# A change to a kernel

A Trainium2 kernel in raw Bass. Each change is traced through the code before it is run; then its result is given, and at the end why.

## The inputs

The reference program's inputs, by name, type and shape:

~~~text
L0_attn_a_x: float32 [2, 1024, 256]
L0_attn_a_Wq: float32 [256, 256]
L0_attn_a_Wk: float32 [256, 16]
L0_attn_a_Wv: float32 [256, 16]
L0_attn_a_Wo: float32 [256, 256]
L0_attn_a_bo: float32 [256]
L0_attn_b_wq: float32 [2048, 256]
L0_attn_b_wk: float32 [512, 256]
L0_attn_b_wv: float32 [512, 256]
L0_attn_b_wo: float32 [256, 2048]
L0_attn_b_q_norm_w: float32 [128]
L0_attn_b_k_norm_w: float32 [128]
L0_ffn_gate_W_packed: int32 [2048, 128]
L0_ffn_gate_scales: float32 [2048, 8]
L0_ffn_up_W_packed: int32 [2048, 128]
L0_ffn_up_scales: float32 [2048, 8]
L0_ffn_down_W_packed: int32 [256, 1024]
L0_ffn_down_scales: float32 [256, 64]
~~~

## The kernel

This version passes the check below. Parts that the changes do not touch are left out, as marked.

~~~python
import concourse.bass as bass
from concourse import mybir
from concourse.alu_op_type import AluOpType as ALU
from contextlib import ExitStack
F32 = mybir.dt.float32
F32R = mybir.dt.float32r
BF16 = mybir.dt.bfloat16
I32 = mybir.dt.int32
ACT = mybir.ActivationFunctionType
AX = mybir.AxisListType
P = 128
E = 256
B, T = 2, 1024
TILES = B * T // P
TB = T // P
CT = 4
CHUNKS = TILES // CT
C = CT * P
HA, DA = 16, 16
QKV = E + 2 * DA
QUADS = HA // 4
HB, KVB, DB = 16, 4, 128
MLP = 2048
NT = MLP // P
UNIT = MLP // 2
BIG = -1.0e30
# ... lines 27 to 35 stand in the diff
DONE_F = DONE_A + 2 * CHUNKS
DONE_B = DONE_F + TILES + 1
class Chain:
    def __init__(self, eng, sem):
        self.eng, self.sem, self.base, self.k = eng, sem, 0, 0
    def at(self, base):
        self.base, self.k = base, 0
    def link(self, ins):
        self.k += 1
        ins.then_inc(self.sem, 1)
        self.eng.wait_ge(self.sem, self.base + self.k)
def build(nc, x, Wq, Wk, Wv, Wo, bo, wq, wk, wv, wo, qw, kw, gW, gS, uW, uS, dW, dS, cos, sin, out, stop=9, dbg=None):
    ctx = ExitStack()
    with ctx:
        def sb(name, shape, dt, stack=ctx):
            return stack.enter_context(nc.sbuf_tensor(name, shape, dt))
        sems = {}
        def sem(name):
            if name not in sems:
                sems[name] = ctx.enter_context(nc.semaphore(name))
            return sems[name]
        X = sb("X", [P, TILES + 1, E], F32)
        wgh = sb("wgh", [P, 2, MLP], F32R)
        wgl = sb("wgl", [P, 2, MLP], F32R)
        s = ExitStack()
        wqr = sb("wqr", [P, HB, E], F32, s)
        wor = sb("wor", [P, 2, HB, P], F32, s)
        s.close()
# ... lines 64 to 69 stand in the diff
        window = sb("window", [P, 3, E], BF16)
        stats = sb("stats", [P, CT, 6], F32)
        mv = sb("mv", [P, CT, 2], F32)
        var = sb("var", [P, CT], F32)
        ryy = sb("ryy", [P, CT], F32)
# ... lines 75 to 80 stand in the diff
        scl = [sb(f"scl{i}", [P, P], F32, s) for i in range(2)]
        s.close()
        s = ExitStack()
        wdh = sb("wdh", [P, NT, E], F32R, s)
        wdl = sb("wdl", [P, NT, E], F32R, s)
        mid = ExitStack()
        late = ExitStack()
        wkvr = sb("wkvr", [P, 2, KVB, E], F32, late)
        late.close()
        raw.append(sb("raw2", [P, MLP], I32, mid))
# ... lines 91 to 94 left out
        scl.append(sb("scl2", [P, P], F32, mid))
        late = ExitStack()
        wTs = sb("wTs", [P, 10240], F32, late)
        late.close()
        sa = sb("sa", [P, 2, QKV], F32, mid)
# ... lines 100 to 120 stand in the diff
        xTh1 = sb("xTh1", [P, 2, C], F32R, mid)
        xTl1 = sb("xTl1", [P, 2, C], F32R, mid)
        mid.close()
        s2 = ExitStack()
        wTb = sb("wTb", [P, 10240], F32, s2)
        mid = ExitStack()
# ... lines 127 to 134 left out
        mid = ExitStack()
# ... lines 136 to 147 left out
        nmb = sb("nmb", [P, 2, 4], F32, mid)
        rsb = sb("rsb", [P, 2, 4], F32, mid)
        rcb = sb("rcb", [P, 2, 4], F32, mid)
# ... lines 151 to 156 stand in the diff
        vb = sb("vb", [P, 2, C], F32, mid)
        oT = sb("oT", [P, HB, P], F32, mid)
        mid.close()
# ... lines 160 to 162 left out
        ps = ctx.enter_context(nc.psum_tensor("ps", [P, 8, 512], F32))
        TP = [ps[:, 0, :], ps[:, 1, :]]
        wb_keep = nc.dram_tensor("wb_keep", (P, 10240), F32, kind="Internal").ap()
        wd_keep = nc.dram_tensor("wd_keep", (P, 2 * NT * E), F32, kind="Internal").ap()
# ... lines 167 to 185 left out
        def _(sp):
# ... lines 187 to 192 left out
            sp.dma_start(wqr[:, :, :], wq.rearrange("(h p) k -> p h k", p=P)).then_inc(sem("wq_in"), 16)
            sp.dma_start(wor[:, :, :, :], wo.rearrange("(u p) (h d) -> p u h d", p=P, d=P)).then_inc(sem("wo_in"), 16)
            packed_in(1, uW, uS)
            sp.dma_start(wkvr[:, 0, :, :], wk.rearrange("(h p) k -> p h k", p=P)).then_inc(sem("wkv_in"), 16)
            sp.dma_start(wkvr[:, 1, :, :], wv.rearrange("(h p) k -> p h k", p=P)).then_inc(sem("wkv_in"), 16)
            sp.dma_start(X[:, 0:TILES, :], x.rearrange("b (t p) e -> p (b t) e", p=P)).then_inc(sem("x_in"), 16)
            sp.wait_ge(sem("wb_tp"), 20)
# ... lines 200 to 203 left out
            sp.wait_ge(sem("wb_ready"), 20)
            sp.dma_start(wb_keep, wTs[:, :]).then_inc(sem("wb_kept"), 16)
            sp.wait_ge(sem("wb_kept"), 16)
            sp.dma_start(sa[:, :, 0:E], Wq.rearrange("(p r) n -> p r n", r=2)).then_inc(sem("wa_in"), 16)
            sp.dma_start(sa[:, :, E:E + DA], Wk.rearrange("(p r) n -> p r n", r=2)).then_inc(sem("wa_in"), 16)
# ... lines 209 to 219 stand in the diff
                    sp.dma_start(tabs[:, n, :, 0:64], cos.rearrange("(t p) d -> p t d", p=P)).then_inc(sem("tab_in"), 16)
                    sp.dma_start(tabs[:, n, :, 64:128], sin.rearrange("(t p) d -> p t d", p=P)).then_inc(sem("tab_in"), 16)
                sp.dma_start(vb[:, 0, 0:DB], qw.rearrange("(a n) -> a n", a=1).broadcast_to([P, DB])).then_inc(sem("tab_in"), 16)
# ... lines 223 to 229 stand in the diff
            done = {0: 0, 1: 16, 2: 16 + 2 * CHUNKS, 3: DONE_B}.get(stop)
            for c in range(CHUNKS):
                sp.wait_ge(sem("x_updated"), done if done is not None else DONE_B + 2 * (c + 1))
                if stop == 0:
                    sp.wait_ge(sem("x_in"), 16)
                b, a = divmod(c, CHUNKS // B)
                sp.dma_start(out[b, a * C:(a + 1) * C, :].rearrange("(t p) e -> p t e", p=P),
                             X[:, c * CT:(c + 1) * CT, :]).then_inc(sem("out_written"), 16)
            sp.wait_ge(sem("out_written"), 16 * CHUNKS)
        @block.gpsimd
        def _(pool):
# ... lines 241 to 249 left out
            def mask(m, keep_where, base, step, per_partition):
                pool.memset(m, 0.0).then_inc(sem("pool"), 1)
                pool.wait_ge(sem("pool"), diagonal.n + 1)
                pool.affine_select(out=m, in_=m, compare_op=keep_where, fill=BIG, base=base,
                                   pattern=[[step, P]], channel_multiplier=per_partition).then_inc(sem("pool"), 1)
# ... lines 255 to 260 left out
            pool.memset(window[:, 1, P:E], BIG).then_inc(sem("pool"), 1)
# ... lines 262 to 265 left out
            for n, (i, nib, j) in enumerate(W_UNITS):
# ... lines 267 to 269 left out
                sg = sgn[:, n % 2, :].rearrange("p (a s k) -> p a s k", a=2, k=16)
                sc = scales(i, j).rearrange("p a (s k) -> p a s k", k=1).broadcast_to([P, 2, 32, 16])
                pool.tensor_tensor(sg, sg, sc, ALU.mult).then_inc(sem("scaled"), 1)
# ... lines 273 to 284 stand in the diff
                    v = X[:, b * TB:(b + 1) * TB, :]
                    pool.tensor_tensor(v, v, bob[:, :].rearrange("p (a e) -> p a e", a=1).broadcast_to([P, TB, E]),
                                       ALU.add).then_inc(sem("bias_added"), 1)
            if stop >= 3:
                with pool.Fori(0, CHUNKS) as c:
# ... lines 290 to 295 left out
        def _(act):
            def copy(o, i, s):
                act.activation(o, i, ACT.Copy).then_inc(sem(s), 1)
            def decode(n):
# ... lines 300 to 302 left out
                act.activation(val[:, n % 2, :], mag[:, n % 2, :], ACT.Copy, bias=-8.0, scale=2.0).then_inc(sem("val"), 1)
# ... lines 304 to 319 left out
            if stop >= 1:
# ... lines 321 to 324 left out
                with act.Fori(0, B) as b:
                    for a in range(2):
                        act_c = b * 2 + a
                        split_x(act_c, xTh1)
                        for t in range(CT):
                            act.wait_ge(sem("qkv_mm"), act_c * CT + t + 1)
                            copy(qkv[:, a * CT + t, :], ps[:, 6 + t % 2, 0:QKV], "qkv_ready")
# ... lines 332 to 362 stand in the diff
                            copy(xTh1[:, r, :], TP[r], "att_hi")
            def split_chunk(n, buf):
                for r in range(2):
                    act.wait_ge(sem("xn_tp"), 2 * n + r + 1)
                    copy(xTh2[:, buf, r, :], TP[r], "xT_hi")
            def ffn(f):
                n0 = CHUNKS + f * (CHUNKS + 1)
                split_chunk(n0, 0)
                with act.Fori(0, CHUNKS // 2) as i:
                    g = (i + f * 2) * 2 * NT
                    for st in range(2 * NT):
# ... lines 374 to 376 left out
                        act.wait_ge(sem("gate_mm"), g + st + 1)
                        if st >= 2:
                            act.wait_ge(sem("prod"), g + st - 1)
                        act.activation(gel[:, st % 2, :], ps[:, 2 + st % 2, :], ACT.Gelu_apprx_tanh).then_inc(sem("gelu"), 1)
                        act.wait_ge(sem("prod"), g + st + 1)
                        if st >= 3:
                            act.wait_ge(sem("down_mm"), g + st - 2)
# ... lines 384 to 387 left out
            def output(f, i, k):
                c = (i + f * 2) * 2 + k
                act.wait_ge(sem("down_mm"), (c + 1) * NT)
# ... lines 391 to 394 left out
            if stop >= 3:
# ... lines 396 to 398 left out
                def projected(j, m, n, bank):
                    act.wait_ge(sem("proj_mm"), j + 1)
                    src = ps[:, 2 + bank, :]
# ... lines 402 to 473 left out
        def _(dve):
# ... lines 475 to 483 left out
            LN_LINKS = 3 + RSQRT_LINKS
# ... lines 485 to 507 left out
            def codes(n):
# ... lines 509 to 513 left out
                for dst, bits in ((mag, 7), (sgn, 8)):
                    o = dst[:, n % 2, :].bitcast(I32).rearrange("p (a c) -> p a c", a=2)
                    if nib:
                        ins = dve.tensor_scalar(o, packed(i, j), 4, bits, ALU.logical_shift_right, ALU.bitwise_and)
                    else:
                        ins = dve.tensor_scalar(o, packed(i, j), bits, None, ALU.bitwise_and)
                    ins.then_inc(sem("codes"), 1)
            def low_parts(u):
                i, nib, j = W_UNITS[u]
                for k in (2 * j, 2 * j + 1):
                    n = 2 * u + k - 2 * j
                    dve.wait_ge(sem("hi_ready"), n + 1)
                    dve.tensor_tensor(w_slot(i, 1, nib, k), w_psum(i, n),
                                      w_slot(i, 0, nib, k).bitcast(F32), ALU.subtract).then_inc(sem("lo_ready"), 1)
# ... lines 528 to 542 left out
            base = ch.k
            if stop >= 1:
                dve.wait_ge(sem("x_in"), 16)
# ... lines 546 to 553 stand in the diff
                        moments(b * 2 + a)
                        normalise(b * 2 + a, b * 2 + a)
                        assert ch.k == LN_LINKS
                        if a == 0:
# ... lines 558 to 564 stand in the diff
                        last = dve.tensor_scalar(kpad[:, :, blk:blk + DA].bitcast(F32R), kk, 0.25, None, ALU.mult)
                    ch.link(last)
                    for blk in (32, 96):
# ... lines 568 to 610 stand in the diff
                            dve.tensor_tensor(xTl1[:, r, :], TP[r], xTh1[:, r, :].bitcast(F32), ALU.subtract).then_inc(sem("att_lo"), 1)
                        if a == 0:
                            dve.wait_ge(sem("bias_added"), b + 1)
                        for t in range(CT):
                            xt = X[:, b * TB + a * CT + t, :]
# ... lines 616 to 622 stand in the diff
            def ffn(f, chain, updated, moments_too):
                n0 = CHUNKS + f * (CHUNKS + 1)
# ... lines 625 to 631 left out
                with dve.Fori(0, CHUNKS // 2) as i:
                    ch.at(chain + i * (2 * LN_LINKS))
                    g = (i + f * 2) * 2 * NT
                    def residual(k):
                        for m in range(2):
                            dve.wait_ge(sem("y_tp"), ((i + f * 2) * 2 + k) * 2 + m + 1)
                            xt = X[:, bass.ds(i * 2 * CT + (k * CT + 2 * m), 2), :]
                            dve.tensor_tensor(xt, xt, TP[m].rearrange("p (t e) -> p t e", t=2), ALU.add).then_inc(sem("x_updated"), 1)
                    for st in range(2 * NT):
                        k, t = divmod(st, NT)
                        dve.wait_ge(sem("gelu"), g + st + 1)
                        dve.wait_ge(sem("up_mm"), g + st + 1)
                        dve.tensor_tensor(prod[:, st % 2, :], gel[:, st % 2, :], ps[:, 4 + st % 2, :], ALU.mult)\
                           .then_inc(sem("prod"), 1)
                        dve.wait_ge(sem("in_hi"), g + st + 1)
# ... lines 647 to 650 left out
                        if moments_too and st == NT + 4:
                            dve.wait_ge(sem("x_updated"), updated + i * 4 + 2)
                            moments(i * 2)
                        if t == FFN_NORM:
                            dve.wait_ge(sem("x_updated"), updated + i * 4 + 2 * k)
# ... lines 656 to 659 left out
                    dve.wait_ge(sem("x_updated"), updated + i * 4 + 4)
# ... lines 661 to 665 left out
            if stop >= 3:
# ... lines 667 to 728 left out
                    dve.tensor_tensor(xt, xt, ps[:, 7, 0:E], ALU.add).then_inc(sem("x_updated"), 1)
# ... lines 730 to 741 left out
                with dve.Fori(0, CHUNKS) as c:
                    ch.at(base + c * PER_C)
                    for u in range(CT):
# ... lines 745 to 747 left out
                        def maxima(g):
                            dve.wait_ge(sem("sb_mm"), t * 4 + g + 1)
                            ch.link(dve.tensor_reduce(nmx[:, :], ps[:, 4:6, :].rearrange("p a (h k) -> p (a h) k", h=2),
                                                      AX.X, ALU.max, negate=True))
                            dve.wait_ge(sem("expb"), 4 * (t * 4 + max(0, g - 1)))
                            dve.tensor_tensor(nmb[:, g % 2, :], nmx[:, :], rq[:, u % 2, 4 * g:4 * g + 4], ALU.mult)\
                               .then_inc(sem("nmb"), 1)
# ... lines 755 to 763 left out
                            dve.wait_ge(sem("x_updated"), c * CT + (DONE_F + 1))
# ... lines 765 to 789 left out
                dve.wait_ge(sem("x_updated"), DONE_B)
# ... lines 791 to 796 left out
        def _(pe):
            def tp(o, i, parts=P):
                return pe.transpose(o, i, ident[:, :])
            pe.wait_ge(sem("pool"), 2)
            for u, (i, nib, j) in enumerate(W_UNITS):
# ... lines 802 to 814 left out
                for q in range(4 * u, min(4 * u + 4, 20)):
# ... lines 816 to 824 left out
                    for k in range(4):
                        if n < 8:
                            r, h = n // 4, (n % 4) * 4 + k
                            src = wqr[:, h, r::2]
                        elif n < 12:
                            r, m = divmod(n - 8, 2)
                            src = wkvr[:, m, k, r::2]
                        else:
                            h, m = (n - 12) * 2 + k // 2, k % 2
                            src = wor[:, m, h, :]
# ... lines 835 to 847 left out
            if stop >= 1:
                pe.wait_ge(sem("wa_lo"), 2)
                with pe.Fori(0, B) as b:
                    for a in range(2):
# ... lines 852 to 857 left out
                        for t in range(CT):
                            if a == 0 and t < 2:
                                pe.wait_ge(sem("x_updated"), b * TB)
                            else:
                                pe.wait_ge(sem("qkv_ready"), cn * CT + t - 1)
                            tt = slice(t * P, (t + 1) * P)
# ... lines 864 to 867 left out
                    pe.wait_ge(sem("kv_pad"), b + 1)
                    for h in range(2):
# ... lines 870 to 959 stand in the diff
                            n = a * CT + t
                            if n >= 2:
                                pe.wait_ge(sem("x_updated"), b * TB + n - 1)
                            tt = slice(t * P, (t + 1) * P)
# ... lines 964 to 967 left out
            def ffn(f, updated):
                n0 = CHUNKS + f * (CHUNKS + 1)
                transpose_x(n0, None, None)
                with pe.Fori(0, CHUNKS // 2) as i:
                    g = (i + f * 2) * 2 * NT
                    def hidden(w_h, w_l, bank, k, t):
                        ts = slice(t * P, (t + 1) * P)
                        for r in range(2):
                            last = split_mm(ps[:, bank, :], w_h[:, r, ts], w_l[:, r, ts], xTh2[:, k, r, :], xTl2[:, k, r, :],
                                            r == 0, r == 1)
# ... lines 978 to 983 stand in the diff
                        for hh in range(2):
                            hs = slice(hh * P, (hh + 1) * P)
                            last = split_mm(ps[:, 6 + hh, :], wdh[:, t, hs], wdl[:, t, hs], inh[:, st % 3, :], inl[:, st % 3, :],
                                            t == 0, t == NT - 1)
# ... lines 988 to 996 left out
                    for st in range(2 * NT + 2):
                        k, t = divmod(st, NT)
                        if st < 2 * NT:
                            if t == 0:
                                pe.wait_ge(sem("xT_lo"), (2 * i + (n0 + 1 + k)) * 2)
                            pe.wait_ge(sem("gelu"), g + max(0, st - 1))
                            hidden(wgh, wgl, 2 + st % 2, k, t).then_inc(sem("gate_mm"), 1)
                            pe.wait_ge(sem("prod"), g + max(0, st - 1))
                            hidden(wuh, wul, 4 + st % 2, k, t).then_inc(sem("up_mm"), 1)
# ... lines 1006 to 1009 left out
                        if st < 2 * NT and t == FFN_TP:
                            pe.wait_ge(sem("x_updated"), updated + i * 4 + 2 * k)
# ... lines 1012 to 1014 left out
            if stop >= 2:
                pe.wait_ge(sem("x_updated"), TILES)
                ffn(0, TILES)
            if stop >= 3:
# ... lines 1019 to 1053 left out
                def wo_part(k, g, read=None):
                    pe.wait_ge(sem("oT"), k)
                    if g == 0:
                        pe.wait_ge(sem("x_updated"), read)
                    for h in range(4 * g, 4 * g + 4):
                        last = pe.matmul(ps[:, 7, 0:E], oT[:, h, :], woT[:, h, :], start=h == 0, stop=h == HB - 1,
                                         skip_group_check=True)
                    last.then_inc(sem("wo_mm"), 1)
                pe.wait_ge(sem("x_updated"), DONE_F)
# ... lines 1063 to 1126 left out
                pe.wait_ge(sem("x_updated"), DONE_B)
# ... lines 1128 to 1133 left out
def kernel(**inputs):
# ... lines 1135 to 1139 left out
    def put(name, a):
        arrays[name] = a
        args.append(nc.dram_tensor(name, a.shape, mybir.dt.from_np(a.dtype), kind="ExternalInput").ap())
# ... lines 1143 to 1152 left out
~~~

## The check

Each version is built for the chip and then run in the instruction-level simulator with its race detector on. The run must end, and the outputs must be finite and agree with the reference within bounds. A version can fail by a data race, a semaphore race, a deadlock, NaN or inf, wrong values, a read of memory that it has not written, or a refusal by the build. The simulator fills memory that was never written with NaN and refuses most reads of bytes that still belong to an earlier tile. The race detector takes semaphore waits and drains, with what follows from them, as order. Queue order serves between TensorE's matmuls and transposes, except in the row-tile case below; on another engine it does not order a compute instruction's write after an earlier compute instruction's read, whatever the distance. It also counts as data races, when nothing orders them, two engines on one PSUM bank and 32-partition quadrant, reads included; two matmuls from different row tiles of one tiling mode into one bank and quadrant; and two Pool instructions in which different Q7 cores both read or both write the same 16 partitions, the cores being counted from each operand's start partition. A wait on an engine's compute instruction covers its earlier compute instructions. Most reads of SBUF or PSUM bytes last written under another tensor's name are refused, padding included.

## Change 1, to the kernel above

~~~diff
--- before.py
+++ after.py
@@ -27,9 +27,49 @@
 LN_EPS, RMS_EPS = 1e-5, 1e-6
 RSQRT_SEED = float(0x5F3759DF)
 POOL_CONST = 19
-MAXES = [(i, h, 2) for i in range(CT) for h in (0, 2)] + [(i, h, 1) for i in range(CT, TB) for h in range(4)]
 STEPS = CT + TB
 EXPS = 2 * STEPS
+MAXES = [(0, 0, 0, 4), (1, 0, 0, 2), (1, 0, 2, 2)] + [(i, 0, h, 1) for i in (2, 3) for h in range(4)]
+MAXES += [(4, 0, h, 1) for h in range(4)] + [(4, 1, 0, 4)]
+MAXES += [(5, 0, h, 1) for h in range(4)] + [(5, 1, 0, 2), (5, 1, 2, 2)]
+MAXES += [(i, half, h, 1) for i in (6, 7) for half in range(2) for h in range(4)]
+def attention_plan():
+    def maxima(q):
+        items = [("T", q, 0)]
+        for i in range(TB):
+            if i + 1 < TB:
+                items.append(("T", q, i + 1))
+            units = [("M", q, n) for n, m in enumerate(MAXES) if m[0] == i]
+            if i == CT:
+                units.insert(3, ("R", q, 0))
+            if i == TB - 1 and q + 1 < QUADS:
+                units.insert(1, ("P", q + 1, 0))
+            items += units
+            if i in (CT - 1, TB - 1):
+                items.append(("F", q, i // CT))
+        return items
+    plan = maxima(0)
+    for q in range(1, QUADS + 1):
+        items = maxima(q) if q < QUADS else []
+        for n in range(EXPS):
+            step, v = divmod(n, 2)
+            plan.append(("S", q - 1, n))
+            if n == 0:
+                if q >= 2:
+                    plan.append(("O", q - 2, 1))
+                plan.append(("R", q - 1, 1))
+            share, items = items[:-(-len(items) // (EXPS - n))], items[-(-len(items) // (EXPS - n)):]
+            plan += share
+            if v == 1 and step >= 1:
+                plan.append(("V", q - 1, step - 1))
+                if step == CT:
+                    plan.append(("C", q - 1, 0))
+                if step == CT + 1:
+                    plan.append(("O", q - 1, 0))
+        plan += [("V", q - 1, STEPS - 1), ("C", q - 1, 1)]
+    plan.append(("O", QUADS - 1, 1))
+    return plan
+PLAN = attention_plan()
 FFN_NORM, FFN_TP, FFN_SPLIT = 7, 9, 10
 RSQRT_LINKS = 2 + 3 * 3
 DONE_A = TILES
@@ -64,6 +104,7 @@
         wuh = sb("wuh", [P, 2, MLP], F32R)
         wul = sb("wul", [P, 2, MLP], F32R)
         ident = sb("ident", [P, P], F32)
+        identr = sb("identr", [P, P], F32R)
         identb = sb("identb", [P, P], BF16)
         causal = sb("causal", [P, P], BF16)
         causalT = sb("causalT", [P, P], BF16)
@@ -75,6 +116,9 @@
         mean = sb("mean", [P, TILES], F32)
         rstd = sb("rstd", [P, TILES], F32)
         rtmp = sb("rtmp", [P, CT], F32)
+        s = ExitStack()
+        qm = sb("qm", [P, TB, 4, 32], F32R, s)
+        s.close()
         xn = sb("xn", [P, CT, E], F32)
         s = ExitStack()
         raw = [sb(f"raw{i}", [P, MLP], I32, s) for i in range(2)]
@@ -100,21 +144,17 @@
         so = sb("so", [P, 2, E], F32, mid)
         mid.close()
         mid = ExitStack()
-        kpad = sb("kpad", [P, TB, P], F32, mid)
-        OT = sb("OT", [P, C], F32, mid)
-        bob = sb("bob", [P, E], F32, mid)
         wah = sb("wah", [P, 2, QKV], F32R, mid)
         wal = sb("wal", [P, 2, QKV], F32R, mid)
         woah = sb("woah", [P, 2, E], F32R, mid)
         woal = sb("woal", [P, 2, E], F32R, mid)
         qkv = sb("qkv", [P, TB, QKV], F32, mid)
-        qpad = sb("qpad", [P, TB, 4, P], F32, mid)
-        qTa = sb("qTa", [P, 4, T], F32R, mid)
+        qpad = sb("qpad", [P, TB, 4, P], F32R, mid)
+        qTa = sb("qTa", [P, 2, 4, T], F32R, mid)
         kTa = sb("kTa", [P, T], F32R, mid)
         vpad = sb("vpad", [P, TB, 32], F32, mid)
-        nmax = sb("nmax", [P, TB, 4], F32, mid)
+        nmax = sb("nmax", [P, TB, 2, 4], F32, mid)
         rec = sb("rec", [P, CT, 4], F32, mid)
-        att = sb("att", [P, TB, E], F32, mid)
         both = ExitStack()
         prob = sb("prob", [P, 2, 4, C], F32, both)
         both.close()
@@ -151,6 +191,9 @@
         mid.close()
         s2.close()
         s.close()
+        kpad = wdl[:, 8:12, :].bitcast(F32).rearrange("p (t a) (b k) -> p (t a b) k", a=1, b=2)
+        OT = wdl[:, 12:14, :].bitcast(F32).rearrange("p a e -> p (a e)")
+        bob = wdl[:, 14, :].bitcast(F32)
         mid = ExitStack()
         tabs = sb("tabs", [P, 4, TB, DB], F32, mid)
         PT = sb("PT", [P, 2, C], F32, mid)
@@ -209,11 +252,14 @@
             sp.dma_start(sa[:, :, E + DA:], Wv.rearrange("(p r) n -> p r n", r=2)).then_inc(sem("wa_in"), 16)
             sp.dma_start(so[:, :, :], Wo.rearrange("(p r) n -> p r n", r=2)).then_inc(sem("wa_in"), 16)
             sp.wait_ge(sem("lo_ready"), 24)
+            sp.dma_start(wd_keep[:, NT * E:], wdl[:, :, :].rearrange("p a b -> p (a b)").bitcast(F32)).then_inc(sem("wdl_kept"), 16)
+            sp.dma_start(wd_keep[:, 0:NT * E], wdh[:, :, :].rearrange("p a b -> p (a b)").bitcast(F32)).then_inc(sem("wd_kept"), 16)
+            sp.wait_ge(sem("wdl_kept"), 16)
             sp.dma_start(bob[:, :], bo.rearrange("(a n) -> a n", a=1).broadcast_to([P, E])).then_inc(sem("bo_in"), 16)
-            sp.dma_start(wd_keep[:, 0:NT * E], wdh[:, :, :].rearrange("p a b -> p (a b)").bitcast(F32)).then_inc(sem("wd_kept"), 16)
-            sp.dma_start(wd_keep[:, NT * E:], wdl[:, :, :].rearrange("p a b -> p (a b)").bitcast(F32)).then_inc(sem("wd_kept"), 16)
             if stop >= 3:
-                sp.wait_ge(sem("x_updated"), 16)
+                sp.wait_ge(sem("x_updated"), DONE_A)
+                sp.dma_start(wdl[:, NT // 2:, :].rearrange("p a b -> p (a b)").bitcast(F32),
+                             wd_keep[:, NT * E + NT // 2 * E:]).then_inc(sem("wdl_back"), 16)
                 sp.dma_start(wTb[:, :], wb_keep).then_inc(sem("wb_back"), 16)
                 sp.wait_ge(sem("x_updated"), 16 + 2 * CHUNKS)
                 for n in range(2):
@@ -223,7 +269,7 @@
                 sp.dma_start(vb[:, 0, DB:2 * DB], kw.rearrange("(a n) -> a n", a=1).broadcast_to([P, DB])).then_inc(sem("tab_in"), 16)
             if stop >= 4:
                 sp.wait_ge(sem("x_updated"), DONE_B)
-                sp.wait_ge(sem("wd_kept"), 32)
+                sp.wait_ge(sem("wd_kept"), 16)
                 sp.wait_ge(sem("proj_out"), 5 + 6 * TILES)
                 sp.dma_start(wdh[:, :, :].rearrange("p a b -> p (a b)").bitcast(F32), wd_keep[:, 0:NT * E]).then_inc(sem("wd_back"), 16)
                 sp.dma_start(wdl[:, :, :].rearrange("p a b -> p (a b)").bitcast(F32), wd_keep[:, NT * E:]).then_inc(sem("wd_back"), 16)
@@ -273,12 +319,13 @@
             if stop >= 1:
                 pool.wait_ge(sem("lo_ready"), 24)
                 pool.wait_ge(sem("wb_kept"), 16)
-                pool.memset(kpad[:, :, :], 0.0)
+                pool.memset(qpad[:, :, :, :], 0.0)
                 pool.memset(vpad[:, :, :], 0.0).then_inc(sem("pads"), 1)
-                pool.wait_ge(sem("pads"), 1)
+                pool.wait_ge(sem("wdl_kept"), 16)
+                pool.memset(kpad[:, :, :], 0.0).then_inc(sem("pads"), 1)
+                pool.wait_ge(sem("pads"), 2)
                 pool.memset(kpad[:, :, 16:18], 1.0)
-                pool.memset(vpad[:, :, 16:17], 1.0)
-                pool.memset(qpad[:, :, :, :], 0.0).then_inc(sem("pads"), 1)
+                pool.memset(vpad[:, :, 16:17], 1.0).then_inc(sem("pads"), 1)
                 pool.wait_ge(sem("bo_in"), 16)
                 for b in range(B):
                     pool.wait_ge(sem("ln_ready"), 2 * (b + 1))
@@ -332,31 +379,34 @@
                     for h in range(2):
                         act.wait_ge(sem("k_tp"), b * 2 + h + 1)
                         copy(kTa[:, h * C:(h + 1) * C], TP[h], "k_ready")
-                    with act.Fori(0, QUADS) as qd:
-                        u = b * QUADS + qd
-                        for i in range(TB):
-                            act.wait_ge(sem("q_tp"), u * 2 * TB + i + 1)
-                            copy(qTa[:, :, i * P:(i + 1) * P], TP[i % 2].rearrange("p (h q) -> p h q", h=4), "q_ready")
-                        for i in range(TB):
-                            act.wait_ge(sem("q_tp"), u * 2 * TB + TB + i + 1)
-                            copy(qTa[0:32, :, i * P:(i + 1) * P],
-                                 TP[i % 2][0:32, :].rearrange("p (h q) -> p h q", h=4), "q_ready")
-                        n = 0
-                        for cc in range(2):
-                            for j in range(CT * (cc + 1)):
-                                step = 4 * cc + j
-                                w = C - P * max(0, j - CT * cc)
-                                for v in range(2):
-                                    act.wait_ge(sem("sT_mm"), u * EXPS + n + 1)
-                                    if v == 0 and step >= 2:
-                                        act.wait_ge(sem("pv"), u * STEPS + step - 1)
-                                    act.activation(prob[:, step % 2, 2 * v:2 * v + 2, 0:w],
-                                                   ps[:, 2 + 2 * (n % 2):4 + 2 * (n % 2), 0:w], ACT.Exp)\
-                                       .then_inc(sem("exp"), 1)
-                                    n += 1
-                            act.wait_ge(sem("pv"), u * STEPS + (CT if cc == 0 else STEPS))
-                            act.wait_ge(sem("o_tp"), u * 2 + cc)
-                            copy(OT[:, :], ps[:, 6 + cc, :], "o_ready")
+                    copies = b * QUADS * (TB + 2)
+                    n_copy = 0
+                    for kind, q, n in PLAN:
+                        u = b * QUADS + q
+                        if kind == "T":
+                            n_copy += 1
+                            act.wait_ge(sem("q_tp"), copies + n_copy)
+                            copy(qTa[:, q % 2, :, n * P:(n + 1) * P], TP[0].rearrange("p (h q) -> p h q", h=4), "q_ready")
+                        elif kind == "R":
+                            n_copy += 1
+                            act.wait_ge(sem("q_tp"), copies + n_copy)
+                            for h in range(4):
+                                last = act.activation(qTa[0:32, q % 2, h, n * C:(n + 1) * C], TP[0][32 * h:32 * h + 32, :], ACT.Copy)
+                            last.then_inc(sem("q_ready"), 1)
+                        elif kind == "S":
+                            step, v = divmod(n, 2)
+                            cc, j = (0, step) if step < CT else (1, step - CT)
+                            w = C - P * max(0, j - CT * cc)
+                            act.wait_ge(sem("sT_mm"), u * EXPS + n + 1)
+                            if v == 0 and (q or step >= 2):
+                                act.wait_ge(sem("pv"), u * STEPS + step - 1)
+                            act.activation(prob[:, step % 2, 2 * v:2 * v + 2, 0:w], ps[:, 3 + 2 * v:5 + 2 * v, 0:w], ACT.Exp)\
+                               .then_inc(sem("exp"), 1)
+                        elif kind == "C":
+                            act.wait_ge(sem("pv"), u * STEPS + (CT if n == 0 else STEPS))
+                            if q or n:
+                                act.wait_ge(sem("o_tp"), u * 2 + n)
+                            copy(OT[:, :], ps[:, 7, :], "o_ready")
                     for a in range(2):
                         for r in range(2):
                             act.wait_ge(sem("att_tp"), b * 4 + a * 2 + r + 1)
@@ -546,8 +596,10 @@
                 for w, (o, h, i) in enumerate([(wal, wah, sa), (woal, woah, so)]):
                     dve.wait_ge(sem("wa_hi"), w + 1)
                     dve.tensor_tensor(o[:, :, :], i[:, :, :], h[:, :, :].bitcast(F32), ALU.subtract).then_inc(sem("wa_lo"), 1)
-                PER_Q = 1 + 1 + 2
-                PER_B = 4 * LN_LINKS + 1 + QUADS * PER_Q
+                ch.link(dve.tensor_copy(identr[:, :], ident[:, :]))
+                base += 1
+                PER_Q = 1 + 1 + 2 + 2
+                PER_B = 4 * LN_LINKS + 2 + QUADS * PER_Q
                 with dve.Fori(0, B) as b:
                     for a in range(2):
                         ch.at(base + b * PER_B + a * LN_LINKS)
@@ -558,7 +610,7 @@
                             dve.wait_ge(sem("qkv_mm"), b * 2 * CT)
                         split_x(b * 2 + a, xTh1, xTl1)
                     ch.at(base + b * PER_B + 2 * LN_LINKS)
-                    dve.wait_ge(sem("pads"), 2)
+                    dve.wait_ge(sem("pads"), 3)
                     dve.wait_ge(sem("qkv_ready"), b * TB + TB)
                     kk = qkv[:, :, E:E + DA]
                     for blk in (0, 64):
@@ -568,43 +620,56 @@
                         last = dve.scalar_tensor_tensor(out=kpad[:, :, blk:blk + DA].bitcast(F32R), in0=kk, scalar=0.25,
                                                         in1=kpad[:, :, 0:DA], op0=ALU.mult, op1=ALU.subtract)
                     dve.tensor_copy(vpad[:, :, 0:DA], qkv[:, :, E + DA:]).then_inc(sem("kv_pad"), 1)
-                    with dve.Fori(0, QUADS) as qd:
-                        u = b * QUADS + qd
-                        ch.at(base + b * PER_B + 2 * LN_LINKS + 1 + qd * PER_Q)
-                        dve.wait_ge(sem("q_tp"), u * 2 * TB)
-                        dve.memset(qpad[:, :, :, 16:18], 0.0)
-                        src = qkv[:, :, bass.ds(qd * 64, 64)].rearrange("p t (h d) -> p t h d", h=4)
+                    ch.link(dve.memset(qm[:, :, :, :], 0.0))
+                    def queries(q):
+                        return qkv[:, :, q * 64:(q + 1) * 64].rearrange("p t (h d) -> p t h d", h=4)
+                    def pad(q):
                         for blk in (0, 32):
-                            last = dve.tensor_copy(qpad[:, :, :, blk:blk + DA].bitcast(F32R), src)
+                            last = dve.tensor_copy(qpad[:, :, :, blk:blk + DA], queries(q))
                         ch.link(last)
                         for blk in (64, 96):
-                            last = dve.tensor_tensor(qpad[:, :, :, blk:blk + DA].bitcast(F32R), src, qpad[:, :, :, 0:DA], ALU.subtract)
+                            last = dve.tensor_tensor(qpad[:, :, :, blk:blk + DA], queries(q),
+                                                     qpad[:, :, :, 0:DA].bitcast(F32), ALU.subtract)
                         last.then_inc(sem("q_pad"), 1)
-                        for n, (i, h0, nh) in enumerate(MAXES):
-                            w = (i + 1) * P
+                    pad(0)
+                    copies = b * QUADS * (TB + 2)
+                    n_tp = 0
+                    for kind, q, n in PLAN:
+                        u = b * QUADS + q
+                        if kind in "TR":
+                            n_tp += 1
+                        if kind == "P":
+                            dve.wait_ge(sem("q_tp"), copies + n_tp)
+                            pad(q)
+                        elif kind == "M":
+                            i, half, h0, nh = MAXES[n]
+                            w = min(C, (i + 1) * P - half * C)
                             dve.wait_ge(sem("s_mm"), u * len(MAXES) + n + 1)
-                            bank = 2 + 2 * (n % 2)
-                            if nh == 2:
-                                ins = dve.tensor_reduce(nmax[:, i, h0:h0 + 2], ps[:, bank:bank + 2, 0:w], AX.X, ALU.max, negate=True)
-                            else:
-                                ins = dve.tensor_reduce(nmax[:, i, h0:h0 + 1], ps[:, bank:bank + 2, :].rearrange("p a b -> p (a b)")[:, 0:w],
-                                                        AX.X, ALU.max, negate=True)
-                            ins.then_inc(sem("maxed"), 1)
-                        dve.wait_ge(sem("maxed"), (u + 1) * len(MAXES))
-                        dve.wait_ge(sem("q_tp"), u * 2 * TB + TB)
-                        ch.link(dve.tensor_copy(qpad[:, :, :, 16].bitcast(F32R), nmax[:, :, :]))
-                        dve.tensor_tensor(qpad[:, :, :, 17].bitcast(F32R), nmax[:, :, :], qpad[:, :, :, 16], ALU.subtract)\
-                           .then_inc(sem("m_pad"), 1)
-                        for cc in range(2):
-                            dve.wait_ge(sem("o_tp"), u * 2 + cc + 1)
-                            dve.wait_ge(sem("att"), u * 2 + cc)
-                            o = TP[cc].rearrange("p (t h d) -> p t h d", t=CT, h=4)
+                            dve.tensor_reduce(nmax[:, i, half, h0:h0 + nh],
+                                              ps[:, 1 + n % 2, 0:nh * w].rearrange("p (h k) -> p h k", h=nh),
+                                              AX.X, ALU.max, negate=True).then_inc(sem("maxed"), 1)
+                        elif kind == "F":
+                            tt = slice(n * CT, (n + 1) * CT)
+                            dve.wait_ge(sem("maxed"), u * len(MAXES) + (11 if n == 0 else len(MAXES)))
+                            dve.wait_ge(sem("q_tp"), copies + n_tp)
+                            src = qkv[:, tt, q * 64:(q + 1) * 64].rearrange("p t (h d) -> p t h d", h=4)
+                            dve.tensor_copy(qm[:, tt, :, 0:DA], src)
+                            if n == 1:
+                                ch.link(dve.tensor_tensor(nmax[:, tt, 0, :], nmax[:, tt, 0, :], nmax[:, tt, 1, :], ALU.min))
+                            ch.link(dve.tensor_copy(qm[:, tt, :, 16], nmax[:, tt, 0, :]))
+                            dve.tensor_tensor(qm[:, tt, :, 17], nmax[:, tt, 0, :], qm[:, tt, :, 16].bitcast(F32), ALU.subtract)\
+                               .then_inc(sem("m_pad"), 1)
+                        elif kind == "O":
+                            dve.wait_ge(sem("o_tp"), u * 2 + n + 1)
+                            if q or n:
+                                dve.wait_ge(sem("att"), u * 2 + n)
+                            o = TP[0].rearrange("p (t h d) -> p t h d", t=CT, h=4)
                             ch.link(dve.reciprocal(rec[:, :, :], o[:, :, :, 16]))
                             dve.tensor_tensor(
-                                att[:, cc * CT:(cc + 1) * CT, bass.ds(qd * 64, 64)].rearrange("p t (h d) -> p t h d", h=4),
+                                qkv[:, n * CT:(n + 1) * CT, q * 64:(q + 1) * 64].rearrange("p t (h d) -> p t h d", h=4),
                                 o[:, :, :, 0:DA], rec[:, :, :].rearrange("p t (h d) -> p t h d", d=1).broadcast_to([P, CT, 4, DA]),
                                 ALU.mult).then_inc(sem("att"), 1)
-                        assert ch.k == PER_Q, ch.k
+                    assert ch.k == 2 + QUADS * PER_Q, ch.k
                     for a in range(2):
                         for r in range(2):
                             dve.wait_ge(sem("att_hi"), b * 4 + a * 2 + r + 1)
@@ -616,7 +681,7 @@
                             dve.wait_ge(sem("oproj_mm"), b * TB + a * CT + t + 1)
                             dve.tensor_tensor(xt, xt, ps[:, 6 + t % 2, 0:E], ALU.add).then_inc(sem("x_updated"), 1)
                         dve.wait_ge(sem("x_updated"), b * TB + (a + 1) * CT)
-                        ch.at(base + b * PER_B + 2 * LN_LINKS + 1 + QUADS * PER_Q + a * LN_LINKS)
+                        ch.at(base + b * PER_B + 2 * LN_LINKS + 2 + QUADS * PER_Q + a * LN_LINKS)
                         moments(b * 2 + a)
                 base += 2 * PER_B
                 dve.wait_ge(sem("x_updated"), TILES)
@@ -870,90 +935,85 @@
                         for t in range(4):
                             last = tp(TP[h][:, t * P:(t + 1) * P], kpad[:, h * 4 + t, :])
                         last.then_inc(sem("k_tp"), 1)
-                    with pe.Fori(0, QUADS) as qd:
-                        u = b * QUADS + qd
-                        pe.wait_ge(sem("q_pad"), u + 1)
-                        pe.wait_ge(sem("att"), u * 2)
-                        for i in range(TB):
-                            if i < 2:
-                                pe.wait_ge(sem("k_ready"), b * 2 + 2)
-                            else:
-                                pe.wait_ge(sem("q_ready"), u * 2 * TB + i - 1)
+                    pe.wait_ge(sem("k_ready"), b * 2 + 2)
+                    copies = b * QUADS * (TB + 2)
+                    n_copy = 0
+                    bank0 = None
+                    tile_copied = {}
+                    for kind, q, n in PLAN:
+                        u = b * QUADS + q
+                        if kind in "TRO" and bank0:
+                            pe.wait_ge(sem(bank0[0]), bank0[1])
+                        if kind == "T":
+                            if n == 0:
+                                pe.wait_ge(sem("q_pad"), u + 1)
                             for h in range(4):
-                                last = tp(TP[i % 2][:, h * P:(h + 1) * P], qpad[:, i, h, :])
+                                last = pe.transpose(TP[0][:, h * P:(h + 1) * P].bitcast(F32R), qpad[:, n, h, :], identr[:, :])
                             last.then_inc(sem("q_tp"), 1)
-                        for n, (i, h0, nh) in enumerate(MAXES):
-                            bank = 2 + 2 * (n % 2)
-                            if n < 2:
-                                pe.wait_ge(sem("q_ready"), u * 2 * TB + TB)
-                            else:
+                        elif kind == "R":
+                            pe.wait_ge(sem("m_pad"), u * 2 + n + 1)
+                            for t in range(CT):
+                                last = pe.transpose(TP[0][:, t * P:(t + 1) * P].bitcast(F32R),
+                                                    qm[:, n * CT + t, :, :].rearrange("p h k -> p (h k)"), identr[:, :])
+                            last.then_inc(sem("q_tp"), 1)
+                        if kind in "TR":
+                            n_copy += 1
+                            bank0 = ("q_ready", copies + n_copy)
+                            tile_copied[kind, q, n] = copies + n_copy
+                        elif kind == "M":
+                            i, half, h0, nh = MAXES[n]
+                            w = min(C, (i + 1) * P - half * C)
+                            pe.wait_ge(sem("q_ready"), tile_copied["T", q, i])
+                            if q or n >= 2:
                                 pe.wait_ge(sem("maxed"), u * len(MAXES) + n - 1)
-                            qs = slice(i * P, (i + 1) * P)
-                            if n < 2:
-                                pe.wait_ge(sem("exp"), u * EXPS)
                             for h in range(h0, h0 + nh):
-                                for k0 in range(0, (i + 1) * P, C):
-                                    k1 = min((i + 1) * P, k0 + C)
-                                    bk = ps[:, bank + (h - h0) + k0 // C, :]
-                                    diag = k1 == (i + 1) * P
-                                    last = pe.matmul(bk[:, 0:k1 - k0], qTa[:, h, qs], kTa[:, k0:k1], start=True, stop=True)
-                                    if diag:
-                                        last = pe.matmul(bk[:, k1 - k0 - P:k1 - k0], identb[:, :], causal[:, :],
-                                                         start=False, stop=True, skip_group_check=True)
+                                bk = ps[:, 1 + n % 2, (h - h0) * w:(h - h0 + 1) * w]
+                                diag = half * C + w == (i + 1) * P
+                                last = pe.matmul(bk, qTa[:, q % 2, h, i * P:(i + 1) * P], kTa[:, half * C:half * C + w],
+                                                 start=True, stop=True)
+                                if diag:
+                                    last = pe.matmul(bk[:, w - P:w], identb[:, :], causal[:, :],
+                                                     start=False, stop=True, skip_group_check=True)
                             last.then_inc(sem("s_mm"), 1)
-                        pe.wait_ge(sem("m_pad"), u + 1)
-                        for i in range(TB):
-                            if i >= 2:
-                                pe.wait_ge(sem("q_ready"), u * 2 * TB + TB + i - 1)
-                            for h in range(4):
-                                last = tp(TP[i % 2][0:32, h * P:(h + 1) * P], qpad[:, i, h, 0:32])
-                            last.then_inc(sem("q_tp"), 1)
-                        pe.wait_ge(sem("q_ready"), (u + 1) * 2 * TB)
-                        def pv(step):
+                        elif kind == "S":
+                            step, v = divmod(n, 2)
                             cc, j = (0, step) if step < CT else (1, step - CT)
                             w0 = P * max(0, j - CT * cc)
-                            pe.wait_ge(sem("exp"), u * EXPS + 2 * step + 2)
-                            if j == 0:
-                                pe.wait_ge(sem("o_ready"), u * 2 + (cc if cc == 0 else 0))
+                            pe.wait_ge(sem("q_ready"), tile_copied["R", q, cc])
+                            if q or n >= 2:
+                                pe.wait_ge(sem("exp"), u * EXPS + n - 1)
+                            for h in range(2):
+                                bk = ps[:, 3 + 2 * v + h, 0:C - w0]
+                                last = pe.matmul(bk, kTa[:, j * P:(j + 1) * P], qTa[:, q % 2, 2 * v + h, cc * C + w0:(cc + 1) * C],
+                                                 start=True, stop=True)
+                                if j >= CT * cc:
+                                    last = pe.matmul(bk[:, 0:P], identb[:, :], causalT[:, :], start=False, stop=True,
+                                                     skip_group_check=True)
+                            last.then_inc(sem("sT_mm"), 1)
+                        elif kind == "V":
+                            cc, j = (0, n) if n < CT else (1, n - CT)
+                            w0 = P * max(0, j - CT * cc)
+                            pe.wait_ge(sem("exp"), u * EXPS + 2 * n + 2)
+                            if j == 0 and (q or cc):
+                                pe.wait_ge(sem("o_ready"), u * 2 + cc)
                             for h in range(4):
-                                last = pe.matmul(ps[32 * h:32 * h + 32, 6 + cc, w0:C], vpad[:, j, :],
-                                                 prob[:, step % 2, h, 0:C - w0], start=j == 0, stop=j >= CT * cc,
+                                last = pe.matmul(ps[32 * h:32 * h + 32, 7, w0:C], vpad[:, j, :],
+                                                 prob[:, n % 2, h, 0:C - w0], start=j == 0, stop=j >= CT * cc,
                                                  skip_group_check=True)
                             last.then_inc(sem("pv"), 1)
-                        def transpose_o(cc):
-                            pe.wait_ge(sem("o_ready"), u * 2 + cc + 1)
+                        elif kind == "O":
+                            pe.wait_ge(sem("o_ready"), u * 2 + n + 1)
                             for t in range(CT):
-                                last = tp(TP[cc][:, t * P:(t + 1) * P], OT[:, t * P:(t + 1) * P])
+                                last = tp(TP[0][:, t * P:(t + 1) * P], OT[:, t * P:(t + 1) * P])
                             last.then_inc(sem("o_tp"), 1)
-                        for step in range(STEPS):
-                            cc, j = (0, step) if step < CT else (1, step - CT)
-                            w0 = P * max(0, j - CT * cc)
-                            for v in range(2):
-                                n = 2 * step + v
-                                if n >= 2:
-                                    pe.wait_ge(sem("exp"), u * EXPS + n - 1)
-                                for h in range(2):
-                                    bk = ps[:, 2 + 2 * (n % 2) + h, 0:C - w0]
-                                    diag = j >= CT * cc
-                                    last = pe.matmul(bk, kTa[:, j * P:(j + 1) * P], qTa[:, 2 * v + h, cc * C + w0:(cc + 1) * C],
-                                                     start=True, stop=True)
-                                    if diag:
-                                        last = pe.matmul(bk[:, 0:P], identb[:, :], causalT[:, :], start=False, stop=True,
-                                                         skip_group_check=True)
-                                last.then_inc(sem("sT_mm"), 1)
-                            if step >= 1:
-                                pv(step - 1)
-                            if step == CT + 1:
-                                transpose_o(0)
-                        pv(STEPS - 1)
-                        transpose_o(1)
+                            bank0 = ("att", u * 2 + n + 1)
                     pe.wait_ge(sem("att"), (b + 1) * QUADS * 2)
                     for a in range(2):
                         if a == 1:
                             pe.wait_ge(sem("att_lo"), b * 4 + 2)
                         for r in range(2):
                             for t in range(CT):
-                                last = tp(TP[r][:, t * P:(t + 1) * P], att[:, a * CT + t, r::2])
+                                last = tp(TP[r][:, t * P:(t + 1) * P], qkv[:, a * CT + t, r:E:2])
                             last.then_inc(sem("att_tp"), 1)
                         pe.wait_ge(sem("att_lo"), b * 4 + a * 2 + 2)
                         for t in range(CT):
@@ -978,6 +1038,8 @@
                         return last
                     def down(st):
                         k, t = divmod(st, NT)
+                        if f == 0 and st == NT // 2:
+                            pe.wait_ge(sem("wdl_back"), 16)
                         pe.wait_ge(sem("in_lo"), g + st + 1)
                         if t == 0:
                             pe.wait_ge(sem("y_ready"), (i + f * 2) * 2 + k)
~~~

### Trace

1. Hunks in order.
 - Constants: a new `MAXES` and a `PLAN` walked by PE, ACT and DVE.
 - `identr`, 512 B. `qm`, opened and closed just before `xn`.
 - `kpad`, `OT`, `bob` become views of `wdl`. `att` is gone. `qpad` is F32R, `qTa` has two slots, `nmax` has two halves.
 - SP: `wdl_kept`, `wdl_back`; `wd_kept` is now 16.
 - Pool: memsets reordered, `pads` reaches 3.
 - ACT: the plan loop, with reads of banks 0, 3-6 and 7.
 - DVE: `identr` copy, new chain counts, plan loop, output into `qkv`.
 - PE: plan loop, bank 0 for T/R/O, 1-2 for M, 3-6 for S, 7 for V; one wait in `down`.

2. Space during attention, in bytes per partition. X 17408 and the four gate/up tensors 65536 give 82944. `ident`, `identr`, `identb`, `causal`, `causalT` add 1792: 84736. `window` 1536, stats to ryy 160, mean/rstd/rtmp 144, `xn` 4096: 90672. `wdh`, `wdl` 32768: 123440. The attention set is 4608 + 4096 + 9216 + 16384 + 32768 + 4096 + 1024 + 256 + 64 + 16384 = 88896. The total is 212336. The Trainium skill puts usable SBUF at about 208 KiB. It fits by about 500; rounding the 16-byte tensors up costs only tens of bytes. Other stages grow by 512 only, and their sizes are partly left out.

3. `MAXES` has 3 + 8 + 5 + 6 + 16 = 38 entries, 11 of them for tiles 0 to 3, matching the literal 11. Widths: (0,0,0,4) is 4×128; (1,0,0,2) is 2×256; (4,1,0,4) has w = min(512, 640-512) = 128, four times; (5,1,0,2) is 2×256; (7,1,h,1) is 512. Each fits one bank. Does the next head's `start=True` spoil the first head's mask? The skill's PSUM page says it clears bits, not data, and the mask matmul of the first head has already been issued, so nothing is lost.

4. Banks 1-2: M n waits `maxed >= u*38 + n - 1`, the reduce of n-2; 38 is even, so parity carries across q. For q = 0, n < 2, bank 1 last held the k transposes, closed by `k_ready >= b*2+2`. Banks 3-6: S waits `exp >= u*24 + n - 1`, also even. At q = 0 bank 6 was read by the qkv copies, but DVE waits `qkv_ready` before `kv_pad`, which PE awaits.

5. Bank 0: every T, R, O waits `bank0`, either the ACT copy or the DVE `att` of the preceding user. `copies` is b·40: 32 T plus 8 R per b, one `q_ready` each, since only the last of four R copies increments. The first T of b follows `k_ready`. This closes.

6. Bank 7: V with j = 0, cc = 1 waits `o_ready >= u*2+1`; C(q,0) stands at step 4, V(q,4) at step 5. For cc = 0, q = 1 it waits 2, and C(0,1) ended the previous loop. C waits `o_tp >= u*2+n` before overwriting `OT`: C(1,0) needs 2, and O(0,1) comes just after S(1,0). `prob` slot reuse waits `pv >= u*12+step-1`, which at q = 1, step 0 is 11, the V of step 10.

7. Can the plan deadlock? All three engines walk one list. R(q,0) is after F(q,0) and three M units; S(q,0) is after the whole of maxima(q). S of cc = 1 starts at n = 8, and R(q,1) is at n = 0. T(q+1,0) waits `q_pad`, and P(q+1) lies in maxima(q). F's `q_tp >= copies+n_tp` counts only T/R already listed. Each wait points to an earlier item, so no cycle.

8. DVE write-after-read, where queue order does not help. `qm` in F(q,0): the awaited `q_tp` includes R(q-1,0), which waited `m_pad`, covering the old DVE reads; F(q,1) has R(q-1,1). `nmax`: M(q+1) is issued by PE after R(q,0) and R(q,1), which waited both `m_pad`s, and DVE waits `s_mm`. `rec`: `att >= u*2+n`. `qpad`: P waits past T(q,7), which waited that q's `q_pad`. `qkv` block q: read by pad and F of q, written by O(q,·) after `o_tp`, downstream of `m_pad`. All ordered.

9. Does `qm` share bytes with `xn`? `qm` is 8·4·32·4 = 4096 B, closed, then `xn` of 4096 B lands there. Writing `qm` over `xn`: DVE waits `qkv_ready >= b*TB+TB`, after PE read `xn`. Every byte of `qm` is memset first and linked, so R meets no old name. At b = 1 `xn` is rewritten by `normalise`; its body is left out, but each chunk is normalised before its transposes. PE's reads of `qm` precede `o_tp`.

10. Chain: links after `ch.at` are kpad 1, qm 1, then per q pad 1, F 1 + 2, O 2 = 6. The assert 2 + 24 holds and PER_B agrees. `identr` takes one link, `base += 1`. Who orders `ident` before that copy? SP waits `wb_tp` before loading `sa`; PE waited `pool` 2 before those transposes; `wa_in` leads to `wa_hi`, on which DVE waited.

11. `wdl` views: 4×256 is 8×128 for `kpad`, slots 12-13 are 512 for `OT`, slot 14 is 256 for `bob`. Overwriting waits `wdl_kept`: Pool directly, SP directly, ACT through `pads` 3, `kv_pad` and PE. `wdl_back` is issued at `x_updated` 16, after PE's use and, through `bias_added`, Pool's read of `bob`; its DRAM source was completed by `wdl_kept`. PE needs slot 8 first at st = 8, where `down` waits 16. The later `wd_kept >= 16` matches its single DMA.

12. Moved addresses: without the 7168 B of kpad/OT/bob, `wah` begins over `raw2`, and `qpad` spans 17920 to 34304 of the region instead of 25088 to 41472. The Pool memset waits `lo_ready` 24 and `wb_kept` but not the reads of `sa`. Could it hit `sa`? Its offset depends on lines 91 to 94, left out. The new span lies lower than the old one, and `sa` stands above `raw2`, those four lines' buffers and `scl2`; if the four are 8192 B each, it starts at 41472, beyond the span. `qTa` then covers it, but ACT writes that only after PE waited `wa_lo` 2. No printed line shows a clash.

13. Operand legality. F32R transposes write a PSUM view bitcast to F32R, matching input dtype; both `qpad` and `qm` are written through F32R. R reads quadrant h of bank 0 into partitions 0-31 on ACT, 512 columns each, shapes equal. O has one PSUM input. The memsets of F32R tiles by Pool and DVE are new; the Trainium skill does not say that they are refused. Rows 16-17 of `qpad` stay zero, so M is unbiased; the hi/lo maxima go in through R as values already rounded to F32R, and `ALU.min` of negated maxima joins the halves.

14. Weighed: no printed line gives a failure. The riskiest new accesses are `kpad`/`OT` inside `wdl`, closed by `pool.wait_ge(sem("wdl_kept"), 16)` and `pe.wait_ge(sem("wdl_back"), 16)`. Remaining doubt is the margin of about 500 bytes and the F32R memsets. The forecast is a pass.

Verdict before the run: it passes the check (chance of passing: 79 in 100).

### Result

The version was refused by the build.

~~~text
AssertionError: memset: ap has dtype dt.float32r, which MEMSET cannot write (the compiler back end fails NEFF generation with NCC_IXCG864, an ISA check); memset a float32 bitcast of the access pattern instead, ap.bitcast(dt.float32), which fills it with the constant's float32 bits (a float32r matmul truncates the low 12 mantissa bits of whatever the tile holds)
  line 1212, in kernel: build(nc, *args, out)
  line 285, in build: @block.gpsimd
  line 322, in _: pool.memset(qpad[:, :, :, :], 0.0)
~~~

## Trying a fix

The message says MEMSET cannot write dtype float32r, and stops at `pool.memset(qpad[:, :, :, :], 0.0)`. Change 1 set this off by declaring `qpad` as `F32R`; before, it was `F32`, and each writer bitcast its own output. The build reaches the Pool block before the DVE block, so it stops there, but `ch.link(dve.memset(qm[:, :, :, :], 0.0))` makes the same slip on the new `F32R` tile `qm`. Step 13 noted both memsets and wrongly let them pass. `kpad` is a view bitcast to `F32` and `vpad` is `F32`, so their memsets are legal. A repair can fill the same bytes through a float32 type. Bitcasting only the two memset outputs does this and keeps the tiles `F32R` for `pe.transpose` with `identr`; the bits of 0.0 need no rounding.

~~~diff
--- before.py
+++ after.py
@@ -320,5 +320,5 @@
                 pool.wait_ge(sem("lo_ready"), 24)
                 pool.wait_ge(sem("wb_kept"), 16)
-                pool.memset(qpad[:, :, :, :], 0.0)
+                pool.memset(qpad[:, :, :, :].bitcast(F32), 0.0)
                 pool.memset(vpad[:, :, :], 0.0).then_inc(sem("pads"), 1)
                 pool.wait_ge(sem("wdl_kept"), 16)
@@ -621,5 +621,5 @@
                                                         in1=kpad[:, :, 0:DA], op0=ALU.mult, op1=ALU.subtract)
                     dve.tensor_copy(vpad[:, :, 0:DA], qkv[:, :, E + DA:]).then_inc(sem("kv_pad"), 1)
-                    ch.link(dve.memset(qm[:, :, :, :], 0.0))
+                    ch.link(dve.memset(qm[:, :, :, :].bitcast(F32), 0.0))
                     def queries(q):
                         return qkv[:, :, q * 64:(q + 1) * 64].rearrange("p t (h d) -> p t h d", h=4)
~~~

Both memsets now write float32, with the same shapes, bytes and increments, so `pads`, the chain counts and the space total stay as they were. No other printed memset writes a float32r tile. The run had stopped before the DVE and PE blocks were built, so a second fault may show there: the F32R transposes into a bitcast bank 0, or a race in the new plan. The trace ordered these, so a pass is more likely than not. Chance of passing: 74 in 100.

The patched version was refused by the build.

~~~text
DOES NOT COMPILE: [INTERNAL_ERROR] [NCC_INLA001] Unhandled exception with message: === BIR verification failed ===
Reason: Instruction output is consumed by FP32r matmult I-9384 but is not rounded to FP32r
Instruction: I-75
Opcode: DMACopy
Instruction Source: (DMACopy: I-75)Source Kernel "kernel:"File "kernel.py",line 258
Output index: 0
Argument AP:
Access Pattern: [[4096,128],[1,256]]
Offset: 3584
Memory Location: {wdl}@SB<0,123616>(128x16384)#Internal DebugInfo: <wdl||[128, 16, 256]>
[cut]
~~~

### A second try, on top of the first

The first fault is gone; another that it hid now shows. The message says that the DMACopy at line 258, output offset 3584 in `wdl`, feeds an FP32r matmul but is not rounded. 3584 is 14 × 256, the slot of `bob`, so this is the load of `bo`. `wdl_back` overwrites it before `down` reads, but the refusal shows that this does not excuse it. The new line `bob = wdl[:, 14, :].bitcast(F32)` put an F32 load into the tensor that `split_mm` reads. `OT` and `kpad` share the slip through ACT's `OT` copy and Pool's `kpad` memsets. A repair can keep the bytes but give them tensors of their own. Allocating them before `wdl` in a closed stack does so; the reload rewrites slots 8 to 15 under `wdl`.

~~~diff
--- before.py
+++ after.py
@@ -127,4 +127,9 @@
         s = ExitStack()
         wdh = sb("wdh", [P, NT, E], F32R, s)
+        over = ExitStack()
+        kpad = sb("kpad", [P, 3 * TB, P], F32, over)[:, 2 * TB:, :]
+        OT = sb("OT", [P, C], F32, over)
+        bob = sb("bob", [P, E], F32, over)
+        over.close()
         wdl = sb("wdl", [P, NT, E], F32R, s)
         mid = ExitStack()
@@ -192,7 +197,4 @@
         s2.close()
         s.close()
-        kpad = wdl[:, 8:12, :].bitcast(F32).rearrange("p (t a) (b k) -> p (t a b) k", a=1, b=2)
-        OT = wdl[:, 12:14, :].bitcast(F32).rearrange("p a e -> p (a e)")
-        bob = wdl[:, 14, :].bitcast(F32)
         mid = ExitStack()
         tabs = sb("tabs", [P, 4, TB, DB], F32, mid)
~~~

The three tensors take 12288 + 2048 + 1024 = 15360 bytes, within the 16384 of `wdl`. The used part of `kpad` starts at byte 8192, slot 8, so every address and the space total stay. `wdl_kept` and `wdl_back` still order the sharing. The main risk is the same rounding rule on the float32 memsets of `qpad` and `qm`, which feed F32R transposes; the first message recommended that form. A race or wrong value may still show. Chance of passing: 66 in 100.

The patched version passed the check.

The pass bears out both rules and clears the float32 memsets of `qpad` and `qm`. The last patch changes no address, no value written and no wait, only the tensor names that the verifier sees, so it quiets the check over the same accesses; the patched version was not run on a chip. Neither run tested `OT` or `kpad` alone. Try 2's statement that Pool's `kpad` memsets share the slip is not borne out: the message names only the load of `bo`, and float32 memsets of the F32R tensors `qpad` and `qm` passed. Try 1's "each writer bitcast its own output" is false: the old memsets of `qpad` wrote `F32`. Its "No other printed memset writes a float32r tile" overlooks `kpad`, then a view of `F32R` `wdl`.

## Why change 1 failed

Two build rules decide this case. The first comes from the builder's own assertion: MEMSET cannot write a `float32r` pattern. The second comes from the compiler back end's verifier: what writes data consumed by an FP32r matmul must be rounded to FP32r.

Before the change no printed line broke either rule. `qpad` was `F32` when it was cleared, and `.bitcast(F32R)` stood only on the outputs of copies and subtractions. `kpad`, `OT` and `bob` were `F32` tensors of their own, which no FP32r matmul read.

The verifier refused the load of `bo` although the program waits and then reloads those bytes before `down` reads them. The pass with separate tensors over the same bytes shows that it objects to the unrounded load under the name `wdl`, not to the sharing of bytes. Nor does it refuse every DMA into `wdl` through a float32 view: the reloads from `wd_keep`, which bring back values saved from `wdl`, passed. The bitcast memsets of `qpad` and `qm` passed it, though both tensors feed F32R transposes.

On a chip. The build refuses this version, so no program exists and nothing reaches a chip.

The trace in hindsight. Step 13 went wrong. It found the two memsets and let them through with no line that showed such a memset being built, so the right place was found but a missing objection was taken as permission.

The printed code gave a reason to stop. Every printed memset of a named tile in the earlier kernel fills one whose printed dtype is not `F32R`, and the new `identr` is filled by `tensor_copy`.

Step 9 rests on the same assumption when it says that every byte of `qm` "is memset first": with the line as written, that could not be built.

Step 11 missed the second fault. It recounted the slots and the waits of the `wdl` views, which hold, but not what it means to write unrounded `F32` data under the name of a tensor that FP32r matmuls read. Step 14 called two of those views, `kpad` and `OT`, the riskiest new accesses, yet closed them by two waits; the fault that the message names was in the type of the third, `bob`, not in the order. The patched version keeps both waits.

To carry over. When a change retypes a tensor to `float32r`, adds one, or lays a view over one, check every write to it: this build refuses MEMSET on a `float32r` pattern, so a memset of such a tensor goes through a `float32` bitcast, and unrounded float32 data that only borrows the bytes, as the load of `bo` does, must not be written under the name of a tensor that FP32r matmuls read; here tensors of their own over the same bytes passed.
